# A change to a kernel

A Trainium2 kernel in raw Bass. Each change is traced through the code before it is run; then its result is given, and at the end why.

## The inputs

From the reference program:

~~~python
kernel_name = 'mk_macaron_d1_jaxref_r8_386d3d'
_drawn_inputs = setup_inputs
def setup_inputs(seed: int=0):
    np.random.seed(seed)
    _w = jnp.asarray
    def _L0_attn_setup():
        import jax, jax.numpy as jnp
        import numpy as np
        HEADS = 16
        DIM_HEADS = 64
        NUM_BUCKETS = 32
        MAX_DISTANCE = 128
        def _relative_position_bucket(rel_pos, num_buckets=NUM_BUCKETS, max_distance=MAX_DISTANCE):
            n = jnp.maximum(-rel_pos, 0)
            max_exact = num_buckets // 2
            is_small = n < max_exact
            nf = jnp.maximum(n, 1).astype(jnp.float32)
            val_if_large = max_exact + (jnp.log(nf / max_exact) / np.log(max_distance / max_exact) * (num_buckets - max_exact)).astype(jnp.int32)
            val_if_large = jnp.minimum(val_if_large, num_buckets - 1)
            return jnp.where(is_small, n, val_if_large)
        key = jax.random.key(seed)
        ks = jax.random.split(key, 6)
        B, N, D = (2, 256, 128)
        inner = HEADS * DIM_HEADS
        x = jax.random.normal(ks[0], (B, N, D), dtype=jnp.float32)
        Wq = jax.random.normal(ks[1], (D, inner), dtype=jnp.float32) * 0.02
        Wkv = jax.random.normal(ks[2], (D, 2 * DIM_HEADS), dtype=jnp.float32) * 0.02
        Wout = jax.random.normal(ks[3], (inner, D), dtype=jnp.float32) * 0.02
        bout = jnp.zeros((D,), dtype=jnp.float32)
        rel_emb = jax.random.normal(ks[4], (NUM_BUCKETS, HEADS), dtype=jnp.float32) * 0.02
        return {'x': x, 'Wq': Wq, 'Wkv': Wkv, 'Wout': Wout, 'bout': bout, 'rel_emb': rel_emb}
    _L0_attn_in = _L0_attn_setup()
    def _L0_ffn_setup():
        import jax, jax.numpy as jnp
        import numpy as np
        E = 8
        K = 2
        D = 128
        key = jax.random.key(seed)
        k0, k1, k2, k3 = jax.random.split(key, 4)
        x = jax.random.normal(k0, (2, 256, D), dtype=jnp.float32)
        gate_w = jax.random.normal(k1, (D, E), dtype=jnp.float32) * 0.02
        fc_w = jax.random.normal(k2, (E, D, 4 * D), dtype=jnp.float32) * 0.02
        proj_w = jax.random.normal(k3, (E, 4 * D, D), dtype=jnp.float32) * 0.02
        return {'x': x, 'gate_w': gate_w, 'fc_w': fc_w, 'proj_w': proj_w}
    _L0_ffn_in = _L0_ffn_setup()
    _d = {'L0_attn_x': _L0_attn_in['x'], 'L0_attn_Wq': _L0_attn_in['Wq'], 'L0_attn_Wkv': _L0_attn_in['Wkv'], 'L0_attn_Wout': _L0_attn_in['Wout'], 'L0_attn_bout': _L0_attn_in['bout'], 'L0_attn_rel_emb': _L0_attn_in['rel_emb'], 'L0_ffn_gate_w': _L0_ffn_in['gate_w'], 'L0_ffn_fc_w': _L0_ffn_in['fc_w'], 'L0_ffn_proj_w': _L0_ffn_in['proj_w']}
    _x0 = _d['L0_attn_x']
    _d['L0_attn_x'] = jax.random.normal(jax.random.fold_in(jax.random.key(seed), 1), (8, 512, 128), dtype=_x0.dtype)
    del _x0
    return _d
def setup_inputs(seed=0):
    import zlib
    import numpy as np
    out = dict(_drawn_inputs(seed))
    spreads = {'L0_attn_bout': (0.0, 0.1)}
    factors = {'L0_attn_Wq': 8.0, 'L0_attn_Wkv': 3.43, 'L0_attn_Wout': 3.478, 'L0_attn_rel_emb': 8.0}
    for name, (base, spread) in spreads.items():
        noise = np.random.default_rng([zlib.crc32(name.encode()), seed]).standard_normal(out[name].shape)
        drawn = base * np.exp(spread * noise) if base else spread * noise
        out[name] = jnp.asarray(drawn.astype(out[name].dtype))
    for name, factor in factors.items():
        out[name] = (out[name] * factor).astype(out[name].dtype)
    return out
~~~

## The kernel

This version passes the check below. Parts that the changes do not touch are left out, as marked.

~~~python
from contextlib import ExitStack
import math
import numpy as np
import concourse.bass as bass
from concourse import mybir
P = 128
D = 128
BATCH, SEQ = 8, 512
TILES = BATCH * SEQ // P
E, TOPK, F = 8, 2, 512
FC = F // P
ETILES = TILES * TOPK + E
PAIRS = TILES * TOPK
H, DH = 16, 64
HG, NG = 4, 4
QT = SEQ // P
# ... lines 17 to 20 left out
W = D + 2
NOWHERE = 1.0e5
# ... lines 23 to 33 stand in the diff
BF16 = mybir.dt.bfloat16
I32 = mybir.dt.int32
ALU = mybir.AluOpType
ACT = mybir.ActivationFunctionType
AX = mybir.AxisListType.X
ds = bass.ds
# ... lines 40 to 53 left out
def build(nc, x, Wq, Wkv, Wout, bout, rel_emb, gate_w, fc_w, proj_w, out):
    ctx = ExitStack()
    with ctx:
        def sb(name, shape, dt=F32):
            return ctx.enter_context(nc.sbuf_tensor(name, shape, dt))
        def sem(name):
            return ctx.enter_context(nc.semaphore(name))
        xn_dram = nc.dram_tensor("xn_dram", [ROWS, D], F32).ap()
        slot_dram = nc.dram_tensor("slot_dram", [E * ROWS + P, W], F32).ap()
        y1_dram = nc.dram_tensor("y1_dram", [ETILES * P, D], F32).ap()
        y2_dram = nc.dram_tensor("y2_dram", [TILES * P * TOPK, D], F32).ap()
        ROW = SEQ + P
        bias_dram = nc.dram_tensor("bias_dram", [H, P, ROW], F32).ap()
        x_sb = sb("x_sb", [P, TILES, D])
        ident = sb("ident", [P, P])
        ones_bf = sb("ones_bf", [P, P], BF16)
        before = sb("before", [P, P], BF16)
        iota_p = sb("iota_p", [P, P])
        pair_val = sb("pair_val", [P, TOPK])
        tile_val = sb("tile_val", [P, PAIRS])
        rev8 = sb("rev8", [P, E])
        tile_start = sb("tile_start", [P, ETILES])
        gate_sb = sb("gate_sb", [P, E])
# ... lines 77 to 82 left out
        bias_tab = sb("bias_tab", [P, H, SEQ])
        stats = sb("stats", [P, TILES, 6])
        lnt = sb("lnt", [P, 6, TILES])
        mean = sb("mean", [P, TILES])
        rstd = sb("rstd", [P, TILES])
        gw1 = sb("gw1", [P, TILES])
        gw2 = sb("gw2", [P, TILES])
# ... lines 90 to 97 left out
        with ffn:
            def fb(name, shape, dt=F32):
# ... lines 100 to 106 stand in the diff
            ohb = fb("ohb", [P, TILES, E], BF16)
            top = fb("top", [P, 4, TILES])
            scan = fb("scan", [P, 2, 16 + TILES, E])
# ... lines 110 to 115 left out
            pos = fb("pos", [P, PAIRS])
            posi = fb("posi", [P, 2, PAIRS], I32)
            posf = fb("posf", [P, 2, PAIRS])
            tilef = fb("tilef", [P, PAIRS])
            in_tile = fb("in_tile", [P, PAIRS, P], BF16)
            which = fb("which", [P, PAIRS, 2, ETILES], BF16)
# ... lines 122 to 127 left out
            wtmp = fb("wtmp", [P, 2, TILES])
            xr = fb("xr", [P, 4, W])
            rvt = fb("rvt", [P, ETILES])
# ... lines 131 to 148 stand in the diff
            def ab(name, shape, dt=F32):
                return att.enter_context(nc.sbuf_tensor(name, shape, dt))
            yg = ab("yg", [P, QT, TOPK, D])
# ... lines 152 to 157 left out
            prob = [ab(f"prob{n}", [P, HG, (n % QT + 1) * P]) for n in range(8)]
            negmax = ab("negmax", [P, 8])
            lsum = ab("lsum", [P, 8, HG])
            rsum = ab("rsum", [P, 8, HG])
# ... lines 162 to 175 left out
            idx2 = ab("idx2", [P, TOPK, 2 * QT], I32)
        bank = [ctx.enter_context(nc.psum_tensor(f"bank{i}", [P, 512], F32)) for i in range(8)]
        x_in = [sem(f"x_in{i}") for i in range(4)]
# ... lines 179 to 184 stand in the diff
        ln_ln = sem("ln_ln")
# ... lines 186 to 192 stand in the diff
        y1_out = [sem(f"y1_out{i}") for i in range(4)]
        yg_in = [sem(f"yg_in{q}") for q in range(QT)]
        yg_first, yg_done = sem("yg_first"), sem("yg_done")
        lg_diff, lg_exp, hot_done, prefix_ps, onehot_done, inv_ps, route_done = (
            sem(n) for n in ("lg_diff", "lg_exp", "hot_done", "prefix_ps", "onehot_done", "inv_ps", "route_done"))
        xrT_ps, xrT_done, up_ps, gelu_done, y_ps, yo_done = (
            sem(n) for n in ("xrT_ps", "xrT_done", "up_ps", "gelu_done", "y_ps", "yo_done"))
# ... lines 200 to 210 left out
        weights_done, pool_comb, pool_combined = sem("weights_done"), sem("pool_comb"), sem("pool_combined")
        xa_done, misc_ps, misc_hi, misc_free, proj_ps, proj_done, s_ps, s_done, exp_done, rsum_done, norm_done = (
# ... lines 213 to 226 left out
        def carried(eng):
            eng.wait_ge(const_done, carriers[eng])
        def on(k, lag):
            return 0 <= k - lag < ETILES
# ... lines 231 to 237 stand in the diff
        def earlier(b, n, k):
            return (b, n - k) if n >= k else (b - 1, n - k + NU)
        def attention_tasks():
            tasks = {}
            def task(name, cost, needs, takes=None, frees=None, banks=1):
                tasks[name] = (cost, needs, takes and (takes, banks), frees if frees is None or type(frees[0]) is tuple else (frees, 0))
            for b in range(BATCH):
# ... lines 245 to 260 left out
                for g in range(NG):
                    for c in range(2):
                        b2, g2 = (b, g - 2) if g >= 2 else (b - 1, g - 2 + NG)
                        task(("Q", b, g, c), {"pe": 0.7}, [("xTl", b), ("S", b2, g2 * QT + QT - 1, c)], "front")
                        task(("QH", b, g, c), {"act": 0.5}, [("Q", b, g, c), ("S", b2, g2 * QT + QT - 1, c)])
                        task(("QL", b, g, c), {"dve": 0.6}, [("QH", b, g, c)], None, ("Q", b, g, c))
# ... lines 267 to 285 stand in the diff
                    task(("YA", b, n), {"dve": 0.25}, [("Y", b, n), ("BO", b)])
                for q in range(QT):
# ... lines 288 to 319 left out
        def wanted_at(task):
            kind, b = task[0], task[1]
            at = b * PERIOD
            if kind in ("V2", "A2", "I2", "H2", "W2", "W3", "P2", "B2"):
                return pre_at(GROUPS[b], kind) + (task[2] if kind in ("H2", "B2") else 0)
            if kind in ("T2", "C2", "L2", "G2"):
                group = [group for group in GROUPS if PIECES[b][0] in group][0]
                return pre_at(group, kind) - (group[-1] - PIECES[b][-1])
            if kind in ("ST", "X2", "SC"):
                group = [group for group in GROUPS if b in group][0]
                return pre_at(group, kind) - (group[-1] - b)
            if kind in ("S", "TTR", "EXP", "R", "N"):
                g, t = divmod(task[2], QT)
                weight = [S_FIX + x + 1 for x in range(QT)]
                part = 1.0 if len(task) < 4 else (task[3] + 0.25) / 2 if kind == "S" else (task[3] + 0.5) / HG
                passed = sum(weight[:t]) + weight[t] * part
                return at + (g - LEAD) * GROUP + GROUP * passed / sum(weight) + {"S": 0.0, "TTR": 0.2, "EXP": 0.4, "R": 0.5, "N": 0.6}[kind]
            if kind in ("T", "TC", "AV", "O", "Y", "YA"):
                n = task[2]
                last = at + blk(n, n % QT)
                if kind in ("T", "TC"):
                    return at + blk(n, task[3]) + (0.3 if kind == "TC" else 0.0)
                return last + {"AV": 2.0, "O": 2.3, "Y": 2.8, "YA": 3.1}[kind]
            if kind in ("Q", "QH", "QL"):
                return at + (task[2] - LEAD) * GROUP - 2.1 + 0.6 * task[3] + {"Q": 0.0, "QH": 0.1, "QL": 0.2}[kind]
            if kind in ("GA", "CB"):
                return at - LEAD * GROUP + {"GA": -22.0, "CB": -15.0}[kind] + task[2]
            return at - LEAD * GROUP + {"LS": -12.0, "LA": -11.0, "K": -0.7, "KH": -0.6, "KL": -0.5, "xT": -6.0, "xTh": -5.9, "xTl": -5.8, "LN": -8.0, "BO": -7.9,
                                        "V": 5.0, "VC": 5.2}[kind]
        def attention_order():
# ... lines 350 to 361 left out
            for k in tasks:
                if not missing[k]:
# ... lines 364 to 369 stand in the diff
                    if busy[e] > now:
                        continue
                    can = [k for k, when in ready[e].items() if when <= now and
# ... lines 373 to 380 stand in the diff
                    left -= 1
                    busy[e] = now + cost[e]
# ... lines 383 to 404 left out
        ORDER, BANK_OF, TAKEN_FROM = attention_order()
        def counted(engine, kinds, each=1):
            out, total = {}, 0
            for k in ORDER[engine]:
                if k[0] in kinds:
                    total += each(k) if callable(each) else each
                    out[k] = total
            return out
        MISC_PS, S_PS, PT_PS = counted("pe", ("xT", "K", "V", "Q")), counted("pe", ("S",), 2), counted("pe", ("T",))
        AV_PS, PROJ_PS = counted("pe", ("AV",)), counted("pe", ("Y",))
        MISC_HI = counted("act", ("xTh", "KH", "QH"))
        V_DONE, EXP_DONE, OT_DONE = counted("act", ("VC",)), counted("act", ("EXP",)), counted("act", ("O",))
# ... lines 417 to 423 stand in the diff
        def group_of(t):
            return [t in group for group in GROUPS].index(True)
# ... lines 426 to 474 left out
        def _(sp):
            xt = x.rearrange("b (t p) d -> p (b t) d", p=P)
            sp.dma_start(x_sb[:, 0:8, :], xt[:, 0:8, :]).then_inc(x_in[0], 16)
            sp.dma_start(gate_sb[:], gate_w).then_inc(small_in, 16)
            for i in range(1, 4):
# ... lines 480 to 492 stand in the diff
                sp.dma_start(y1_dram[n * P:(n + 1) * P, :], yo[:, n % 4, :]).then_inc(y1_out[n % 4], 16)
            def ffn_sp(r):
                if r == 0:
                    xd = xn_dram.rearrange("(t p) d -> p t d", p=P)
# ... lines 497 to 503 stand in the diff
                sp.wait_ge(route_done, r + 1)
                if r:
                    for z in range(2):
                        sp.wait_ge(slot_out[z], 16 * PAIRS // 2)
                for n in range(ETILES):
                    if r:
                        if n >= 4:
                            sp.wait_ge(xrT_ps, ETILES + n - 3)
                        sp.reg_load(slot_row, rowi[0:1, n:n + 1])
                        row = sp.snap(slot_row, min_val=0, max_val=E * ROWS)
                        if n >= 4:
                            sp.wait_ge(sidx_done, n - 3)
# ... lines 516 to 521 stand in the diff
                    return
                for s in range(4):
                    sp.wait_ge(scattered[s], 4 * ETILES)
                yd = y2_dram.rearrange("(t p k) d -> p t (k d)", p=P, k=TOPK)
                for gi in range(4):
                    sp.dma_start(yc[:, gi, :, :], yd[:, 4 * gi:4 * gi + 4, :]).then_inc(y2_in[gi], 16)
# ... lines 528 to 533 left out
            def fill_sp():
                rows = slot_dram.rearrange("(p r) w -> p r w", p=P)
# ... lines 536 to 554 left out
        def _(gp):
# ... lines 556 to 562 left out
            g.affine_select(out=before[:], in_=before[:], compare_op=ALU.is_gt, fill=0.0,
                            base=0, pattern=[[1, P]], channel_multiplier=-1).then_inc(const_done, 1)
            iota = dict(allow_small_or_imprecise_dtypes=True)
            g.iota(iota_p[:], pattern=[[1, P]], base=0, channel_multiplier=0, **iota).then_inc(const_done, 1)
            g.iota(pair_val[:], pattern=[[1, TOPK]], base=1, channel_multiplier=2, **iota).then_inc(const_done, 1)
            g.iota(tile_val[:], pattern=[[0, TOPK], [1, TILES]], base=0, channel_multiplier=0, **iota).then_inc(const_done, 1)
# ... lines 569 to 574 stand in the diff
            g.memset(fill[:, 0:D], 0.0).then_inc(early_const, 1)
# ... lines 576 to 581 stand in the diff
            for z in range(2):
                g.dma_start(wo_sb[z * DH:(z + 1) * DH, :, :, :].rearrange("p g c d -> p (g c) d"), wo_rows[z]).then_inc(wa_in, 16)
            g.dma_start(embT[:], rel_emb.rearrange("k h -> h k"), allow_slow_non_contiguous=True).then_inc(wa_in, 16)
            g.dma_start(bout_sb[:], bout.rearrange("(a d) -> a d", a=1).to_broadcast([P, D])).then_inc(wa_in, 16)
            gp.wait_ge(wa_in, 96)
            gp.wait_ge(split_hi, 4)
            for low, raw, high in ((wqs[:, 1, :], rawq, wqs[:, 0, :]),
                                   (wks[:, 1, 0:DH], rawkv[:, 0:DH], wks[:, 0, 0:DH]),
                                   (wks[:, 1, DH:P], rawkv[:, 0:DH], wks[:, 0, 0:DH]),
# ... lines 591 to 602 stand in the diff
                k0 = r * ETILES
# ... lines 604 to 636 left out
            def attention_pool():
                for k in ORDER["pool"]:
# ... lines 639 to 653 left out
                    elif kind == "SC":
# ... lines 655 to 657 left out
                        if t == 0:
                            gp.wait_ge(fill_done, 16 * FILLS)
                        j = t % (2 * QT)
                        for c in range(TOPK):
                            g.indirect_dma_start(out=slot_dram, in_=slot[:, j, :], in_offset=None,
                                                 out_offset=bass.IndirectOffsetOnAxis(ap=idx2[:, c, j:j + 1], axis=0),
                                                 ).then_inc(slot_out[half(t)], 16)
# ... lines 665 to 673 stand in the diff
        def _(act):
            a = nc.scalar
            def ln_act(index, own):
                act.wait_ge(ln_var, index + 1)
                a.activation(lnt[:, 3, own], lnt[:, 2, own], ACT.Ln, bias=eps_t[:, 0:1]).then_inc(ln_ln, 1)
# ... lines 679 to 690 stand in the diff
                a.activation(wks[:, 0, DH:P], rawkv[:, 0:DH], ACT.Copy).then_inc(split_hi, 1)
                a.activation(wvs[:, 0, :], rawkv[:, DH:P], ACT.Copy).then_inc(split_hi, 1)
                act.wait_ge(lg_diff, 1)
                a.activation(wtmp[:, 1, :], wtmp[:, 0, :], ACT.Exp).then_inc(lg_exp, 1)
# ... lines 695 to 761 left out
        def _(dve):
            v = nc.vector
            carrier(dve)
            def step_done(ins):
                vstep[0] += 1
                ins.then_inc(dstep, 1)
                dve.wait_ge(dstep, vstep[0])
            def async_done(ins):
                vstep[0] += 1
                ins.then_inc(dstep, 1)
            def waited():
                dve.wait_ge(dstep, vstep[0])
# ... lines 774 to 780 left out
            def variance(done, index, own):
                waited()
                me, m2e, mo, m2o = (stats[:, own, s] for s in (1, 2, 4, 5))
                async_done(v.tensor_tensor(lnt[:, 0, own], me, mo, ALU.add))
                async_done(v.tensor_tensor(lnt[:, 1, own], me, mo, ALU.subtract))
                async_done(v.tensor_tensor(lnt[:, 5, own], m2e, m2o, ALU.add))
                waited()
                async_done(v.tensor_scalar(mean[:, own], lnt[:, 0, own], 0.5, None, ALU.mult))
                step_done(v.scalar_tensor_tensor(out=lnt[:, 3, own], in0=lnt[:, 1, own], scalar=D / 4.0, in1=lnt[:, 1, own],
                                                 op0=ALU.mult, op1=ALU.mult))
                step_done(v.tensor_tensor(lnt[:, 5, own], lnt[:, 5, own], lnt[:, 3, own], ALU.add))
                v.tensor_scalar(lnt[:, 2, own], lnt[:, 5, own], 1.0 / D, None, ALU.mult).then_inc(done, 1)
                dve.wait_ge(done, index + 1)
            def inverse_deviation(done, index, own):
                dve.wait_ge(done, 2 * index + 2)
                y = lnt[:, 4, own]
                step_done(v.tensor_tensor(lnt[:, 0, own], y, y, ALU.mult))
                step_done(v.scalar_tensor_tensor(out=lnt[:, 1, own], in0=lnt[:, 2, own], scalar=EPS, in1=lnt[:, 0, own],
                                                 op0=ALU.add, op1=ALU.mult))
                step_done(v.tensor_scalar(lnt[:, 0, own], lnt[:, 1, own], -0.5, 1.5, ALU.mult, ALU.add))
                step_done(v.tensor_tensor(rstd[:, own], y, lnt[:, 0, own], ALU.mult))
            def bias_row():
                dve.wait_ge(wa_in, 96)
                async_done(v.memset(brow[:, SEQ:], MASKED))
                for k, n0, n1 in bucket_runs():
                    async_done(v.tensor_scalar(brow[:, SEQ - n1:SEQ - n0], embT[:, k:k + 1].to_broadcast([H, n1 - n0]),
                                               DH ** 0.5, None, ALU.mult))
                waited()
                v.engine_nop().then_inc(brow_done, 1)
# ... lines 810 to 830 stand in the diff
                cur = 0
# ... lines 832 to 853 left out
                async_done(v.tensor_scalar(posi[:, 1, :], posi[:, 0, :], 7, None, ALU.logical_shift_right))
                waited()
# ... lines 856 to 887 stand in the diff
                                                 op0=ALU.mult, op1=ALU.add))
                step_done(v.tensor_scalar(invt[:, 1, :], invt[:, 0, :], -1.0, 0.0, ALU.add, ALU.max))
# ... lines 890 to 895 stand in the diff
                step_done(v.tensor_scalar(cnti[:], cnt[:], float(P - 1), None, ALU.add))
# ... lines 897 to 919 left out
                dve.wait_ge(route_done, 2)
# ... lines 921 to 941 stand in the diff
                dve.wait_ge(w1_in, 16 * (r + 1))
# ... lines 943 to 978 left out
            def attention_dve():
                for k in ORDER["dve"]:
# ... lines 981 to 1095 left out
                        v.tensor_tensor_reduce(out=prob[n % 8][:, h, :], in0=BANK_OF["S", b, n, h // 2][h % 2][:, 0:w],
                                               in1=bias_tab[:, HG * (n // QT) + h, SEQ - w:SEQ], scale=-1.0, scalar=3.4e38,
                                               op0=ALU.add, op1=ALU.min,
                                               accum_out=negmax[:, i % 8:i % 8 + 1]).then_inc(s_done, 1)
# ... lines 1100 to 1103 left out
                    elif kind == "TC":
                        _, _, n, jj = k
# ... lines 1106 to 1109 left out
                    elif kind == "YA":
                        _, _, n = k
                        dve.wait_ge(proj_ps, PROJ_PS["Y", b, n])
                        if n < QT:
                            dve.wait_ge(bout_done, BOUT["BO", b])
# ... lines 1115 to 1117 left out
                        v.tensor_tensor(xt, xt, BACK_BANK[n % 2][:, 2 * P:2 * P + D], ALU.add).then_inc(proj_done, 1)
                    elif kind == "ST":
# ... lines 1120 to 1126 stand in the diff
            ffn_dve(1)
# ... lines 1128 to 1135 stand in the diff
                return t_.matmul(dst, lo, mh, start=False, stop=last)
            expert = [pe.alloc_register(f"expert{i}") for i in range(4)]
            def expert_of(s):
# ... lines 1139 to 1157 stand in the diff
                hot = ohb[:].rearrange("p t e -> p (t e)")
# ... lines 1159 to 1166 stand in the diff
            def ffn_pe(r):
                if r == 0:
# ... lines 1169 to 1173 left out
                for k in range(LAST):
# ... lines 1175 to 1181 left out
                    if on(k, 3):
# ... lines 1183 to 1187 left out
                        for c in range(FC):
                            ins = t_.matmul(bank[2 + n % 2][:, c * P:(c + 1) * P], w1t[:, n % 2, c * P:(c + 1) * P], xrT[:, n % 2, :],
                                            start=True, stop=True)
                        ins.then_inc(up_ps, 1)
                    if on(k, 4):
# ... lines 1193 to 1197 left out
                        for c in range(FC):
                            ins = t_.matmul(bank[6 + n % 2][:, 0:D], hT[:, n % 2, c * P:(c + 1) * P],
# ... lines 1200 to 1202 left out
            def attention_pe():
                for k in ORDER["pe"]:
# ... lines 1205 to 1209 left out
                    if kind == "T2":
                        pe.wait_ge(xn2_done, max(XN2_DONE["X2", t] for t in PIECES[b]))
                        for q, t in enumerate(PIECES[b]):
                            ins = t_.transpose(out[:, q * P:(q + 1) * P], slot[:, t % (2 * QT), 0:D], ident[:])
                        ins.then_inc(xnT2_ps, 1)
                    elif kind == "L2":
                        pe.wait_ge(xnT2_sb, XNT2_SB["C2", b])
                        for q in range(len(PIECES[b])):
                            ins = t_.matmul(out[:, q * E:(q + 1) * E], xnT2[:, q * P:(q + 1) * P], gate_sb[:], start=True, stop=True)
# ... lines 1219 to 1309 left out
~~~

## The check

Each version is built for the chip and then run in the instruction-level simulator with its race detector on. The run must end, and the outputs must be finite and agree with the reference within bounds. A version can fail by a data race, a semaphore race, a deadlock, NaN or inf, wrong values, a read of memory that it has not written, or a refusal by the build. The simulator fills memory that was never written with NaN and refuses most reads of bytes that still belong to an earlier tile.

## Change 1, to the kernel above

~~~diff
--- before.py
+++ after.py
@@ -23,11 +23,14 @@
 GROUPS = [range(0, 8), range(8, 16), range(16, 24), range(24, 28), range(28, 30), range(30, 32)]
 PIECES = [range(t, min(t + QT, group[-1] + 1)) for group in GROUPS for t in group[::QT]]
 FILLS = 17
+BIAS_OUT, BIAS_IN = 16, 8
 MASKED = -3.0e38
 GROUP = QT * (QT + 1) // 2
 PERIOD = NG * GROUP + 2
-LEAD = 0.7
+LEAD = 1.1
 S_FIX = 1.1
+ARRAY = {"S": "rows", "AV": "columns"}
+SWITCH, STAY = 0.15, 1.0
 HOP = {"same": 0.12, "other": 0.07, "pe": 0.22, "landing": 3.0}
 F32 = mybir.dt.float32
 F32R = mybir.dt.float32r
@@ -100,7 +103,6 @@
                 return ffn.enter_context(nc.sbuf_tensor(name, shape, dt))
             yo = fb("yo", [P, 4, D])
             xngT = fb("xngT", [P, 2, 4 * P])
-            lg = fb("lg", [P, TILES, E])
             lg2 = fb("lg2", [P, TILES, E])
             eq = fb("eq", [P, TILES, E])
             oh = fb("oh", [P, TOPK, TILES, E])
@@ -131,18 +133,24 @@
             rowf = fb("rowf", [P, ETILES])
             rowi = fb("rowi", [P, ETILES], I32)
             xrT = fb("xrT", [P, 2, P])
-            hg = fb("hg", [P, 2, F])
-            ecmp = hg[:].rearrange("p a f -> p (a f)")[:, 0:ETILES * E].rearrange("p (t e) -> p t e", e=E)
             hT = fb("hT", [P, 2, F])
+            ecmp = hT[:].rearrange("p a f -> p (a f)")[:, 0:ETILES * E].rearrange("p (t e) -> p t e", e=E)
+            brow_buf = fb("brow_buf", [H, SEQ + P])
+            gate_c = fb("gate_c", [P, E])
+            shift = fb("shift", [P, TILES])
+            iota_b = fb("iota_b", [P, P], BF16)
+            start_b = fb("start_b", [P, ETILES], BF16)
             w1_sb = fb("w1_sb", [P, E, F])
             w1t = fb("w1t", [P, 2, F])
-            xn = in_tile[:].bitcast(F32).rearrange("p a b -> p (a b)").rearrange("p (t d) -> p t d", d=D)
+            early = bias_tab[:].rearrange("p h s -> p (h s)")
+            xn = early[:, 0:TILES * D].rearrange("p (t d) -> p t d", d=D)
             yc = in_tile[:].bitcast(F32).rearrange("p a b -> p (a b)").rearrange(
                 "p (u q d) -> p u q d", u=4, q=4)
-            rawq = which[:, 0:28, :, :].bitcast(F32).rearrange("p a b c -> p (a b c)")[:, 0:H * DH]
+            rawq = early[:, TILES * D:TILES * D + H * DH]
             rawkv = xr[:, 0, 0:D]
             embT = fb("embT", [H, BUCKETS])
-            brow = hg[0:H, :, :].rearrange("p a f -> p (a f)")[:, 0:SEQ + P]
+            brow = brow_buf[:]
+            mean_w = yo[:, 0, :]
             ffn_end = nc.sbuf_base
         att = ExitStack()
         with att:
@@ -179,6 +187,7 @@
         w2_in, wa_in, small_in = sem("w2_in"), sem("wa_in"), sem("small_in")
         w1_in, w1_tile = sem("w1_in"), sem("w1_tile")
         const_done, split_hi, split_lo = sem("const_done"), sem("split_hi"), sem("split_lo")
+        mean_ps, gate_done, rstd_done = sem("mean_ps"), sem("gate_done"), sem("rstd_done")
         brow_done, brow_out, bias_in = sem("brow_done"), sem("brow_out"), sem("bias_in")
         dstep = sem("dstep")
         vstep = [0]
@@ -186,7 +195,7 @@
         ln_var = sem("ln_var")
         ln_done = sem("ln_done")
         xn_done, xnT_ps, xnT_sb, logit_ps = (sem(n) for n in ("xn_done", "xnT_ps", "xnT_sb", "logit_ps"))
-        place_done, tiles_done, pool_onehot = sem("place_done"), sem("tiles_done"), sem("pool_onehot")
+        place_done = sem("place_done")
         xn_out = sem("xn_out")
         gathered = [sem(f"gathered{i}") for i in range(4)]
         scattered = [sem(f"scattered{i}") for i in range(4)]
@@ -231,7 +240,7 @@
         NU = NG * QT
         NB = NG * QT * (QT + 1) // 2
         BACK_BANK = [bank[5], bank[6]]
-        FREE_BANKS = {"front": [bank[0], bank[1], bank[2], bank[3], bank[7]], "turned": [bank[4]]}
+        FREE_BANKS = {"front": [bank[0], bank[1], bank[2], bank[3]], "turned": [bank[4], bank[7]]}
         def blk(n, jj):
             g, t = divmod(n, QT)
             return g * (QT * (QT + 1) // 2) + t * (t + 1) // 2 + jj
@@ -267,19 +276,19 @@
                 for n in range(NU):
                     g, t = divmod(n, QT)
                     for c in range(2):
-                        task(("S", b, n, c), {"pe": (0.45, 0.45, 0.6, 0.78)[t]},
+                        task(("S", b, n, c), {"pe": (0.34, 0.34, 0.5, 0.66)[t]},
                              [("KL", b), ("QL", b, g, c), ("T", *earlier(b, n, 8), t)], "front", None, 2)
                     for h in range(HG):
                         task(("TTR", b, n, h), {"dve": (0.28, 0.41, 0.55, 0.68)[t]}, [("S", b, n, h // 2), ("EXP", *earlier(b, n, 2), h)],
                              None, (("S", b, n, h // 2), h % 2))
                         task(("EXP", b, n, h), {"act": (0.385, 0.49, 0.6, 0.71)[t]}, [("TTR", b, n, h), ("R", *earlier(b, n, 8))])
                     task(("R", b, n), {"dve": 0.12}, [("EXP", b, n, h) for h in range(HG)] + [("N", *earlier(b, n, 8))])
-                    task(("N", b, n), {"pool": (1.04, 1.9, 2.75, 3.6)[t]}, [("R", b, n)])
+                    task(("N", b, n), {"pool": (1.25, 2.1, 2.95, 3.8)[t]}, [("R", b, n)])
                     for jj in range(t + 1):
                         task(("T", b, n, jj), {"pe": 0.44}, [("N", b, n)], "turned")
                         task(("TC", b, n, jj), {"act": 0.48, "dve": 0.6}, [("T", b, n, jj), ("AV", *ring_user(b, n, jj))],
                              None, ("T", b, n, jj))
-                    task(("AV", b, n), {"pe": 0.47 * (t + 1) + 0.2}, [("TC", b, n, jj) for jj in range(t + 1)] +
+                    task(("AV", b, n), {"pe": 0.43 * (t + 1) + 0.05}, [("TC", b, n, jj) for jj in range(t + 1)] +
                          ([("VC", b)] if n == 0 else []) + [("YA", *earlier(b, n, 2))])
                     task(("O", b, n), {"act": 0.36}, [("AV", b, n), ("Y", *earlier(b, n, 2))])
                     task(("Y", b, n), {"pe": 0.45}, [("O", b, n)])
@@ -364,6 +373,7 @@
                     for e in known[k]:
                         ready[e][k] = 0.0
             now = 0.0
+            form = "whole"
             left = len(tasks)
             while left:
                 for e in order:
@@ -373,8 +383,11 @@
                            (tasks[k][2] is None or sum(x[0] <= now for x in free[tasks[k][2][0]]) >= tasks[k][2][1])]
                     if not can:
                         continue
-                    k = min(can, key=wanted_at)
+                    k = min(can, key=lambda x: wanted_at(x) + (STAY if e == "pe" and ARRAY.get(x[0], "whole") != form else 0.0))
                     cost, _, takes, frees = tasks[k]
+                    if e == "pe" and ARRAY.get(k[0], "whole") != form:
+                        form = ARRAY.get(k[0], "whole")
+                        cost = {"pe": cost["pe"] + SWITCH}
                     for other in cost:
                         del ready[other][k]
                     order[e].append(k)
@@ -417,7 +430,7 @@
         PT_ACT, PT_DVE = counted("act", ("TC",)), counted("dve", ("TC",))
         MISC_FREE, S_DONE, RSUM = counted("dve", ("xTl", "KL", "QL")), counted("dve", ("TTR",)), counted("dve", ("R",))
         XA_DONE, PROJ_DONE = counted("dve", ("LN",), QT), counted("dve", ("YA",))
-        NORM, BOUT = counted("pool", ("N",)), counted("pool", ("BO",))
+        NORM, BOUT = counted("pool", ("N",), 2), counted("pool", ("BO",))
         YG_DONE = counted("dve", ("CB",), 2)
         XN2_DONE = counted("dve", ("X2",))
         XNT2_PS, XNT2_SB, LOGIT2_PS, LOGIT2_SB = counted("pe", ("T2",)), counted("act", ("C2",)), counted("pe", ("L2",)), counted("dve", ("G2",))
@@ -480,13 +493,20 @@
                 sp.dma_start(x_sb[:, 8 * i:8 * i + 8, :], xt[:, 8 * i:8 * i + 8, :]).then_inc(x_in[i], 16)
             sp.dma_start(w1_sb[:], fc_w.rearrange("e d f -> d e f")).then_inc(w1_in, 16)
             sp.dma_start(w2_sb[:], proj_w.rearrange("e (c p) d -> p e c d", p=P)).then_inc(w2_in, 16)
-            def bias_sp():
-                sp.wait_ge(brow_done, 1)
-                sp.dma_start(bias_dram, brow.unsqueeze(1).to_broadcast([H, P, ROW])).then_inc(brow_out, 16)
-                sp.wait_ge(brow_out, 16)
-                src = bass.AP(tensor=bias_dram.tensor, offset=bias_dram.offset + P - 1,
-                              ap=[[ROW - 1, P], [P * ROW, H], [1, SEQ]])
-                sp.dma_start(bias_tab[:], src).then_inc(bias_in, 16)
+            def bias_out_sp(i):
+                if i == 0:
+                    sp.wait_ge(brow_done, 1)
+                own = slice(i * P // BIAS_OUT, (i + 1) * P // BIAS_OUT)
+                sp.dma_start(bias_dram[:, own, :], brow.unsqueeze(1).to_broadcast([H, P // BIAS_OUT, ROW])).then_inc(brow_out, 16)
+            def bias_in_sp(i):
+                if i == 0:
+                    sp.wait_ge(brow_out, 16 * BIAS_OUT)
+                    sp.wait_ge(xn_out, 64)
+                    sp.wait_ge(split_lo, 4)
+                h0, n = i * H // BIAS_IN, H // BIAS_IN
+                src = bass.AP(tensor=bias_dram.tensor, offset=bias_dram.offset + P - 1 + h0 * P * ROW,
+                              ap=[[ROW - 1, P], [P * ROW, n], [1, SEQ]])
+                sp.dma_start(bias_tab[:, h0:h0 + n, :], src).then_inc(bias_in, 16)
             slot_row = sp.alloc_register("slot_row")
             def y1_out_sp(n):
                 sp.wait_ge(yo_done, n + 1)
@@ -497,7 +517,6 @@
                     with sp.Fori(0, TILES // 8) as i:
                         sp.wait_ge(xn_done, i * 8 + 8)
                         sp.dma_start(xd[:, ds(i * 8, 8), :], xn[:, ds(i * 8, 8), :]).then_inc(xn_out, 16)
-                    bias_sp()
                 if r:
                     sp.wait_ge(proj_done, BATCH * NU)
                     sp.dma_start(w1_sb[:], fc_w.rearrange("e d f -> d e f")).then_inc(w1_in, 16)
@@ -516,6 +535,10 @@
                         sp.dma_start(xr[:, n % 4, :], slot_dram[ds(row, P), :]).then_inc(xr_in[n % 4], 16)
                     if r == 0 and n >= 7:
                         y1_out_sp(n - 7)
+                    if r == 0 and n % 2 == 0 and 0 <= n - 8 < 2 * BIAS_OUT:
+                        bias_out_sp((n - 8) // 2)
+                    if r == 0 and n % 2 == 0 and 0 <= n - 16 - 2 * BIAS_OUT < 2 * BIAS_IN:
+                        bias_in_sp((n - 16 - 2 * BIAS_OUT) // 2)
                 if r == 0:
                     for n in range(ETILES - 7, ETILES):
                         y1_out_sp(n)
@@ -569,6 +592,7 @@
             g.iota(rev8[:], pattern=[[-1, E]], base=E, channel_multiplier=0, **iota).then_inc(const_done, 1)
             g.iota(tile_start[:], pattern=[[P, ETILES]], base=0, channel_multiplier=0, **iota).then_inc(const_done, 1)
             g.memset(eps_t[:], EPS).then_inc(const_done, 1)
+            g.memset(mean_w, 1.0 / D).then_inc(const_done, 1)
             g.iota(id_row[:], pattern=[[2 * P, TILES]], base=0, channel_multiplier=2, **iota).then_inc(early_const, 1)
             g.iota(first_row[:], pattern=[[ROWS, E]], base=0, channel_multiplier=0, **iota).then_inc(early_const, 1)
             g.iota(run[:], pattern=[[ROWS, E]], base=0, channel_multiplier=0, **iota).then_inc(early_const, 1)
@@ -576,6 +600,7 @@
             g.memset(fill[:, D:W], NOWHERE).then_inc(early_const, 1)
             g.memset(scan[:, :, 0:17, :], 0.0).then_inc(const_done, 1)
             g.memset(escan[:, :, 0:5], 0.0).then_inc(const_done, 1)
+            gp.wait_ge(x_in[3], 16)
             g.dma_start(rawq, Wq).then_inc(wa_in, 16)
             g.dma_start(rawkv, Wkv).then_inc(wa_in, 16)
             wo_rows = Wout.rearrange("(c z p) d -> z p c d", z=2, p=DH)
@@ -591,12 +616,6 @@
                                    (wvs[:, 1, :], rawkv[:, DH:P], wvs[:, 0, :])):
                 g.tensor_tensor(out=low, in0=raw, in1=high.bitcast(F32), op=ALU.subtract).then_inc(split_lo, 1)
             def first_lists_pool():
-                for c in range(TOPK):
-                    own = slice(c * TILES, (c + 1) * TILES)
-                    gp.wait_ge(tiles_done, c + 1)
-                    g.tensor_tensor(out=which[:, own, 1, :], in0=which[:, own, 0, :],
-                                    in1=tile_val[:, own].unsqueeze(2).to_broadcast([P, TILES, ETILES]),
-                                    op=ALU.mult).then_inc(pool_onehot, 1)
                 gp.wait_ge(xn_out, 64)
                 gp.wait_ge(route_done, 1)
             def ffn_pool(r):
@@ -665,9 +684,11 @@
                     elif kind == "N":
                         _, _, n = k
                         gp.wait_ge(rsum_done, RSUM["R", b, n])
-                        pv = prob[n % 8][:]
-                        g.tensor_tensor(out=pv, in0=pv, in1=rsum[:, n % 8, :].unsqueeze(2).to_broadcast([P, HG, (n % QT + 1) * P]),
-                                        op=ALU.mult).then_inc(norm_done, 1)
+                        for c in range(2):
+                            hs = slice(2 * c, 2 * c + 2)
+                            pv = prob[n % 8][:, hs, :]
+                            g.tensor_tensor(out=pv, in0=pv, in1=rsum[:, n % 8, hs].unsqueeze(2).to_broadcast([P, 2, (n % QT + 1) * P]),
+                                            op=ALU.mult).then_inc(norm_done, 1)
             attention_pool()
             ffn_pool(1)
         @block.scalar
@@ -679,12 +700,14 @@
                 act.wait_ge(ln_ln, 2 * index + 1)
                 a.activation(lnt[:, 4, own], lnt[:, 3, own], ACT.Exp, scale=-0.5).then_inc(ln_ln, 1)
             def first_lists_act():
-                act.wait_ge(const_done, 13)
+                act.wait_ge(const_done, 14)
+                for i in range(TILES // 4):
+                    act.wait_ge(xnT_ps, i + 1)
+                    a.activation(xngT[:, i % 2, :], bank[i % 2][:], ACT.Copy).then_inc(xnT_sb, 1)
                 ln_act(0, slice(0, TILES))
-                with act.Fori(0, TILES // 8) as i:
-                    for u in range(2):
-                        act.wait_ge(xnT_ps, i * 2 + (u + 1))
-                        a.activation(xngT[:, u, :], bank[u][:], ACT.Copy).then_inc(xnT_sb, 1)
+                act.wait_ge(rstd_done, 1)
+                for t in range(TILES):
+                    a.activation(xn[:, t, :], x_sb[:, t, :], ACT.Identity, scale=rstd[:, t:t + 1], bias=shift[:, t:t + 1]).then_inc(xn_done, 1)
                 act.wait_ge(wa_in, 96)
                 a.activation(wqs[:, 0, :], rawq, ACT.Copy).then_inc(split_hi, 1)
                 a.activation(wks[:, 0, 0:DH], rawkv[:, 0:DH], ACT.Copy).then_inc(split_hi, 1)
@@ -810,21 +833,24 @@
             def first_lists():
                 bc = lambda t: t.unsqueeze(2).to_broadcast([P, TILES, E])
                 dve.wait_ge(logit_ps, TILES)
-                step_done(v.tensor_copy(lg[:].rearrange("p t e -> p (t e)"), bank[2][:, 0:TILES * E]))
+                lg = bank[2][:, 0:TILES * E].rearrange("p (t e) -> p t e", e=E)
                 rev = rev8[:].unsqueeze(1).to_broadcast([P, TILES, E])
                 src = lg
                 for c in range(TOPK):
-                    step_done(v.tensor_reduce(out=top[:, c, :], in_=src[:], op=ALU.max, axis=AX))
-                    step_done(v.tensor_tensor(eq[:], src[:], bc(top[:, c, :]), ALU.is_equal))
+                    step_done(v.tensor_reduce(out=top[:, c, :], in_=src, op=ALU.max, axis=AX))
+                    step_done(v.tensor_tensor(eq[:], src, bc(top[:, c, :]), ALU.is_equal))
                     step_done(v.tensor_tensor(eq[:], eq[:], rev, ALU.mult))
                     step_done(v.tensor_reduce(out=top[:, 2 + c, :], in_=eq[:], op=ALU.max, axis=AX))
                     step_done(v.tensor_tensor(oh[:, c, :, :], rev, bc(top[:, 2 + c, :]), ALU.is_equal))
                     if c == 0:
-                        step_done(v.scalar_tensor_tensor(out=lg2[:], in0=oh[:, 0, :, :], scalar=MASKED, in1=lg[:],
+                        step_done(v.scalar_tensor_tensor(out=lg2[:], in0=oh[:, 0, :, :], scalar=MASKED, in1=lg,
                                                          op0=ALU.mult, op1=ALU.add))
-                        src = lg2
+                        src = lg2[:]
                 v.tensor_tensor(ohb[:], oh[:, 0, :, :], oh[:, 1, :, :], ALU.add).then_inc(hot_done, 1)
-                v.tensor_tensor(wtmp[:, 0, :], top[:, 1, :], top[:, 0, :], ALU.subtract).then_inc(lg_diff, 1)
+                async_done(v.tensor_tensor(wtmp[:, 0, :], top[:, 1, :], top[:, 0, :], ALU.subtract))
+                inverse_deviation(ln_ln, 0, slice(0, TILES))
+                v.scalar_tensor_tensor(out=shift[:], in0=mean[:], scalar=-1.0, in1=rstd[:], op0=ALU.mult, op1=ALU.mult).then_inc(rstd_done, 1)
+                v.tensor_tensor(wtmp[:, 0, :], wtmp[:, 0, :], rstd[:], ALU.mult).then_inc(lg_diff, 1)
                 dve.wait_ge(prefix_ps, 1)
                 tot = bank[3][:, 0:TILES * E].rearrange("p (t e) -> p t e", e=E)
                 step_done(v.tensor_copy(scan[:, 0, 17:16 + TILES, :], tot[:, 0:TILES - 1, :]))
@@ -856,32 +882,17 @@
                 step_done(v.tensor_scalar(posi[:, 0, :], posi[:, 0, :], P - 1, None, ALU.bitwise_and))
                 v.tensor_copy(posf[:], posi[:]).then_inc(place_done, 1)
                 dve.wait_ge(place_done, 1)
-                dve.wait_ge(xn_out, 64)
-                async_done(v.tensor_tensor(tilef[:], pos[:], posf[:, 0, :], ALU.subtract))
-                dve.wait_ge(split_lo, 4)
-                waited()
-                choices = [slice(c * TILES, (c + 1) * TILES) for c in range(TOPK)]
-                for own in choices:
-                    v.tensor_tensor(which[:, own, 0, :], tile_start[:].unsqueeze(1).to_broadcast([P, TILES, ETILES]),
-                                    tilef[:, own].unsqueeze(2).to_broadcast([P, TILES, ETILES]),
-                                    ALU.is_equal).then_inc(tiles_done, 1)
-                for c, own in enumerate(choices):
-                    async_done(v.tensor_tensor(in_tile[:, own, :], iota_p[:].unsqueeze(1).to_broadcast([P, TILES, P]),
-                                               posf[:, 0, own].unsqueeze(2).to_broadcast([P, TILES, P]), ALU.is_equal))
-                    waited()
-                    dve.wait_ge(pool_onehot, c + 1)
-                    v.tensor_scalar(which[:, own, 0, :], which[:, own, 0, :], pair_val[:, c:c + 1], None,
+                step_done(v.tensor_tensor(tilef[:], pos[:], posf[:, 0, :], ALU.subtract))
+                for j in range(PAIRS):
+                    c, t = divmod(j, TILES)
+                    v.tensor_scalar(in_tile[:, j, :], iota_b[:], posf[:, 0, j:j + 1], None, ALU.is_equal)
+                    v.tensor_scalar(which[:, j, 0, :], start_b[:], tilef[:, j:j + 1], pair_val[:, c:c + 1], ALU.is_equal, ALU.mult)
+                    v.tensor_scalar(which[:, j, 1, :], start_b[:], tilef[:, j:j + 1], tile_val[:, j:j + 1], ALU.is_equal,
                                     ALU.mult).then_inc(onehot_done, 1)
-                dve.wait_ge(brow_out, 16)
                 step_done(v.tensor_tensor(ecmp, tile_start[:].unsqueeze(2).to_broadcast([P, ETILES, E]),
                                           ends[:].unsqueeze(1).to_broadcast([P, ETILES, E]), ALU.is_ge))
                 step_done(v.tensor_reduce(out=etf[:], in_=ecmp[:, :, 0:E - 1], op=ALU.add, axis=AX))
                 async_done(v.tensor_copy(etile[:], etf[:]))
-                dve.wait_ge(lg_exp, 1)
-                step_done(v.tensor_scalar(wtmp[:, 0, :], wtmp[:, 1, :], 2.0, 2.0, ALU.mult, ALU.add))
-                step_done(v.reciprocal(gw1[:], wtmp[:, 0, :]))
-                v.tensor_tensor(gw2[:], gw1[:], wtmp[:, 1, :], ALU.mult).then_inc(weights_done, 1)
-                dve.wait_ge(weights_done, 1)
                 dve.wait_ge(inv_ps, 1)
                 step_done(v.tensor_copy(inv[:].rearrange("p a b -> p (a b)"), bank[5][:, 0:2 * ETILES]))
                 step_done(v.scalar_tensor_tensor(out=invt[:, 0, :], in0=inv[:, 1, :], scalar=2.0 * P, in1=inv[:, 0, :],
@@ -890,6 +901,11 @@
                 step_done(v.tensor_copy(gidx[:], invt[:, 1, :]))
                 v.tensor_scalar(gidx[:], gidx[:], 1, None, ALU.logical_shift_right).then_inc(route_done, 1)
                 dve.wait_ge(route_done, 1)
+                dve.wait_ge(lg_exp, 1)
+                step_done(v.tensor_scalar(wtmp[:, 0, :], wtmp[:, 1, :], 2.0, 2.0, ALU.mult, ALU.add))
+                step_done(v.reciprocal(gw1[:], wtmp[:, 0, :]))
+                v.tensor_tensor(gw2[:], gw1[:], wtmp[:, 1, :], ALU.mult).then_inc(weights_done, 1)
+                dve.wait_ge(weights_done, 1)
             def second_lists():
                 step_done(v.memset(escan[:, :, 0:5], 0.0))
                 step_done(v.tensor_tensor(cnt[:], run[:], first_row[:], ALU.subtract))
@@ -921,21 +937,18 @@
             w1_expert = dve.alloc_register("w1_expert")
             def ffn_dve(r):
                 if r == 0:
-                    everything = slice(0, TILES)
+                    dve.wait_ge(const_done, 14)
+                    async_done(v.tensor_copy(iota_b[:], iota_p[:]))
+                    async_done(v.tensor_copy(start_b[:], tile_start[:]))
                     for i in range(4):
                         dve.wait_ge(x_in[i], 16)
                         statistics(range(8 * i, 8 * i + 8))
-                    variance(ln_var, 0, everything)
-                    inverse_deviation(ln_ln, 0, everything)
-                    dve.wait_ge(const_done, 13)
-                    with dve.Fori(0, TILES // 8) as i:
-                        for u in range(8):
-                            t = i * 8 + u
-                            v.tensor_scalar(xn[:, ds(t, 1), :].rearrange("p a d -> p (a d)"),
-                                            x_sb[:, ds(t, 1), :].rearrange("p a d -> p (a d)"),
-                                            mean[:, ds(t, 1)], rstd[:, ds(t, 1)], ALU.subtract, ALU.mult).then_inc(xn_done, 1)
+                        if i == 0:
+                            dve.wait_ge(mean_ps, 1)
+                            v.tensor_tensor(gate_c[:], gate_sb[:], bank[7][:, 0:E], ALU.subtract).then_inc(gate_done, 1)
+                    variance(ln_var, 0, slice(0, TILES))
+                    first_lists()
                     bias_row()
-                    first_lists()
                 else:
                     second_lists()
                 k0 = r * ETILES
@@ -1120,7 +1133,7 @@
                         dve.wait_ge(proj_done, PROJ_DONE["YA", b // QT, NU - QT + b % QT])
                         statistics([b])
             ffn_dve(0)
-            dve.wait_ge(bias_in, 16)
+            dve.wait_ge(bias_in, 16 * BIAS_IN)
             dve.wait_ge(early_const, 5)
             attention_dve()
             dve.wait_ge(proj_done, BATCH * NU)
@@ -1128,8 +1141,7 @@
         @block.tensor
         def _(pe):
             t_ = nc.tensor
-            pe.wait_ge(const_done, 13)
-            pe.wait_ge(small_in, 16)
+            pe.wait_ge(const_done, 14)
             def three(dst, hi, lo, mh, ml, first=True, last=True):
                 t_.matmul(dst, hi, mh, start=first, stop=False)
                 t_.matmul(dst, hi, ml, start=False, stop=False)
@@ -1139,19 +1151,25 @@
                 return pe.snap(expert[s % 4], min_val=0, max_val=E - 1)
             def first_lists_pe():
                 def transposes(gi, u):
-                    pe.wait_ge(xn_done, gi * 4 + 4)
+                    if gi % 2 == 0:
+                        pe.wait_ge(x_in[gi // 2], 16)
                     for q in range(4):
-                        ins = t_.transpose(bank[u][:, q * P:(q + 1) * P], xn[:, gi * 4 + q, :], ident[:])
+                        ins = t_.transpose(bank[u][:, q * P:(q + 1) * P], x_sb[:, gi * 4 + q, :], ident[:])
                     ins.then_inc(xnT_ps, 1)
                 def logits(gi, u):
                     pe.wait_ge(xnT_sb, gi + 1)
                     for q in range(4):
-                        t_.matmul(bank[2][:, (gi * 4 + q) * E:(gi * 4 + q + 1) * E], xngT[:, u, q * P:(q + 1) * P], gate_sb[:],
+                        t_.matmul(bank[2][:, (gi * 4 + q) * E:(gi * 4 + q + 1) * E], xngT[:, u, q * P:(q + 1) * P], gate_c[:],
                                   start=True, stop=True).then_inc(logit_ps, 1)
                 groups = TILES // 4
                 for gi in range(groups + 1):
                     if gi < groups:
                         transposes(gi, gi % 2)
+                    if gi == 0:
+                        pe.wait_ge(small_in, 16)
+                        t_.matmul(bank[7][:, 0:E], mean_w, gate_sb[:], start=True, stop=True).then_inc(mean_ps, 1)
+                    if gi == 1:
+                        pe.wait_ge(gate_done, 1)
                     if gi > 0:
                         logits(gi - 1, (gi - 1) % 2)
                 pe.wait_ge(hot_done, 1)
@@ -1159,8 +1177,8 @@
                 t_.matmul(bank[3][:, 0:TILES * E], ones_bf[:], hot, start=True, stop=True)
                 t_.matmul(bank[4][:, 0:TILES * E], before[:], hot, start=True, stop=True).then_inc(prefix_ps, 1)
                 for c in range(PAIRS):
-                    if c % TILES == 0:
-                        pe.wait_ge(onehot_done, c // TILES + 1)
+                    if c % 8 == 0:
+                        pe.wait_ge(onehot_done, c + 8)
                     ins = t_.matmul(bank[5][:, 0:2 * ETILES], in_tile[:, c, :], which[:, c, :, :].rearrange("p a b -> p (a b)"),
                                     start=(c == 0), stop=(c == PAIRS - 1))
                 ins.then_inc(inv_ps, 1)
~~~

### Trace

1. Hunks in order.
- Constants `BIAS_OUT, BIAS_IN = 16, 8`; `LEAD`, `ARRAY`, `SWITCH`, `STAY` and task costs alter the attention order.
- `lg` is removed. `hg` is removed and `ecmp` aliases `hT`. New: `brow_buf`, `gate_c`, `shift`, `iota_b`, `start_b`. `xn` and `rawq` move into `bias_tab`; `mean_w` is `yo[:, 0, :]`.
- Semaphores `mean_ps`, `gate_done`, `rstd_done` come; `tiles_done`, `pool_onehot` go.
- `bank[7]` moves from "front" to "turned".
- `NORM` counts 2 per task; Pool's "N" is two instructions.
- SP: `bias_sp` splits into 16 stores and 8 loads inside the `n` loop.
- Pool: memset of `mean_w` on `const_done`; wait on `x_in[3]`; the one-hot product leaves.
- ACT: `xngT` copies unrolled and moved first; ACT now writes `xn`.
- DVE: logits read from `bank[2]`; `inverse_deviation`, `shift` and the `wtmp` scaling enter `first_lists`; one-hots per pair; the weights block moves last; `gate_c`; `bias_row` after `first_lists`.
- PE: transposes read `x_sb`; mean matmul into `bank[7]`; `onehot_done` waits every 8 pairs.

2. Counts. `const_done` gains one increment, and the three printed waits go from 13 to 14; the `carriers` values are left out. `xn_out` gets 4 trips × 16 = 64. `brow_out` gets 16 × 16 = 256 = `16 * BIAS_OUT`. `bias_in` gets 8 × 16 = 128 = `16 * BIAS_IN`. All three waits ask for the full total, so no partial sum of DMAs in flight meets them. `norm_done` gets 2 per task, and `NORM` holds the cumulative value after the second.

3. SP loop, `ETILES` = 72. `bias_out_sp` fires at n = 8, 10, …, 38 with i = 0 to 15, rows 8i to 8i+8. `bias_in_sp` fires at n = 48, …, 62 with i = 0 to 7, two heads each. Highest element inside the last head: 127 + 127·639 + 511 = 81791, below 128·640 = 81920, in bounds. Can `sp.wait_ge(brow_done, 1)` at n = 8 block a cycle? `bias_row()` runs on DVE before its expert loop and needs only `wa_in` at 96, which Pool issues after `x_in[3]`. No cycle forms.

4. Aliases in `bias_tab`. `xn` takes elements 0 to 4095 and `rawq` 4096 to 5119 of 8192: disjoint. The loads overwrite both. `sp.wait_ge(xn_out, 64)` covers the DMA reads of `xn`, which followed `xn_done`. `sp.wait_ge(split_lo, 4)` covers Pool's reads of `rawq`, and Pool waited on `split_hi` at 4, which covers ACT's reads. Both aliases are closed.

5. ACT and PE on banks 0, 1. The transposes of gi = 2 overwrite `bank[0]`; `logits(0)` precedes them and holds `pe.wait_ge(xnT_sb, 1)`, so copy 0 has finished. At gi = 7, `logits(5)` waited for `xnT_sb` at 6, covering copy 5 from `bank[1]`. Copy i = 2 overwrites `xngT[:, 0, :]`, read by `logits(0)`; it waits for `xnT_ps` at 3, raised by transposes issued after `logits(0)`. The Trainium skill, "TensorE: Matmul & The Clock Gate", states that matmuls start and end in program order, which closes this.

6. `gate_c`. The mean matmul follows `const_done` at 14 and `small_in`. DVE reads `bank[7]` and `gate_sb` after `dve.wait_ge(mean_ps, 1)`, one PSUM input. PE reads `gate_c` after `gate_done`. `yo[:, 0, :]` is first rewritten in the expert loop, downstream of `mean_ps`. Arithmetic: x·(W − column mean) equals (x − mean)·W, and the positive `rstd` keeps the ranking; the difference is scaled afterwards.

7. Cycle check in the first phase. ACT: 8 copies, then `ln_var` at 1, then `rstd_done`. DVE: `gate_done` after statistics 0, `variance` raises `ln_var`, then `logit_ps` at 32, then `ln_ln` at 2. The logits need only the copies and `gate_done`, both earlier than any wait on DVE's later lines. The chain ends. Reads of `bank[2]` come after all 32 matmuls, each with a single PSUM tensor input.

8. The new tail: `wtmp[:, 0, :]` is written under `async_done`. `inverse_deviation` then runs four `step_done`, each waiting for the whole `vstep[0]`, so the subtraction and `rstd` are complete before `shift` and the multiply read them. ACT reads `rstd` and `shift` after `rstd_done`; `x_sb` landed before DVE's statistics. ACT reads `wtmp[:, 0, :]` after `lg_diff`. The moved weights block overwrites it after `dve.wait_ge(lg_exp, 1)`, so that reuse holds.

9. One-hot loop. `iota_b` holds 0 to 127, exact in bf16. `start_b` holds 128·k for k up to 71, seven significant bits, exact. Both copies are counted in `vstep` and covered by the first `waited()` in `variance`. `tilef` has `step_done`, `posf` has `place_done`. PE waits: c = 0 needs 8, c = 32 needs 40, c = 56 needs 64, the total of 64 increments. Do the first two writes of each trip, which carry no increment, complete before the count rises? The increment rides on the third instruction of the same engine. The Trainium skill, "PSUM — Partial Sum Buffer", calls the VectorE queue strict FIFO and says engine-attached updates fire on completion. The three outputs are disjoint and none reads another, so the increment on the last one covers the trip. bf16 inputs with two fp32 pointer scalars share a scalar dtype, as required.

10. Removed waits. `xn_out`, `split_lo` and `brow_out` on DVE guarded the old aliases of `in_tile`, `which` and `hg`. `in_tile` and `which` now have no earlier user. `ecmp` (576 elements of 1024) sits in `hT`, whose expert-loop writer is left out; its input `up_ps` depends on gathers after `route_done`, which DVE raises after the `ecmp` reduction. `rawkv` in `xr[:, 0, 0:D]` also leaned on `split_lo`: Pool's subtractions precede its gathers on the same queue, and the waits before those gathers are left out. Any remaining use of `hg` or `lg` in `ffn_act` or `second_lists` is likewise not printed.

11. Banks and order. "front" keeps 4 banks against a demand of 2 per "S"; "turned" has 2. The counts follow `ORDER`, and the waits that use `BANK_OF` and `TAKEN_FROM` are left out, as is any wait between the last use of `bank[7]` and a first "T".

12. Space per partition: minus 1024 (`lg`) and 4096 (`hg`), plus 2560 + 32 + 128 + 256 + 144 = 3120 bytes. The net is 2000 bytes less.

13. Weighing. No printed line yields a certain fault: counts agree, no cycle forms, the arithmetic is equivalent. Possible faults, ranked: a race report on the two uncounted one-hot writes or on `rawkv` against the first gather into `xr`; then a race from the new attention order in unprinted lines. The riskiest new access is the bias load over `xn` and `rawq`, closed by `sp.wait_ge(xn_out, 64)` and `sp.wait_ge(split_lo, 4)`. The forecast is a pass, with a data race the likeliest alternative.

Verdict before the run: it passes the check (chance of passing: 62 in 100).

### Result

The version failed with a data race.

~~~text
RaceCondition: Single-core race (core 0)
WRITE(xr) without proper synchronization with prior op READ(xr) which is Pool instruction #33, but this WRITE is only synchronized with Pool instructions through #24. The current op is SDMA packets on SWDGE queue 0 (qPoolDynamic) engines 0,1,2,3,4,5,6,7,8,9,10,11,12,13,14,15 (#6 on engine 0).
Prior Instruction I-1075 :  PL TensorTensor out=[dt.float32r@wks_set+192:[[256, 128], [1, 64]]] in=[dt.float32@xr_set:[[520, 128], [1, 64]], dt.float32@wks_set:[[256, 128], [1, 64]]] op=AluOpType.subtract  update:S[split_lo]++1
Current Instruction I-1081 :  PL DMACopy out=[dt.float32@xr_set:[[520, 128], [1, 128]]] in=[dt.float32@xn_dram_set:[[128, 4096], [1, 128]], dt.int32@gidx_set:[[72, 128], [1, 1]], R[Pool_last_index_1079]] queue=qPoolDynamic mode=Copy oob_is_err=True cce_op=AluOpType.bypass single_packet=False ant_dge_precooked=False  update:S[gathered0]+=16
~~~

## Trying a fix

Step 10 found it: `rawkv` leaned on DVE's removed `split_lo` wait. I-1075, Pool #33, reads `xr` and gather I-1081 writes it, synchronized only through #24. The race detector does not take queue order to complete the read; here Pool is to await `split_lo` at 4 before the gathers are issued.

~~~diff
--- before.py
+++ after.py
@@ -616,4 +616,5 @@
                                    (wvs[:, 1, :], rawkv[:, DH:P], wvs[:, 0, :])):
                 g.tensor_tensor(out=low, in0=raw, in1=high.bitcast(F32), op=ALU.subtract).then_inc(split_lo, 1)
+            gp.wait_ge(split_lo, 4)
             def first_lists_pool():
                 gp.wait_ge(xn_out, 64)
~~~

Four subtractions raise `split_lo` to exactly 4, so the new wait covers every Pool read of `rawkv` before any gather. Those increments precede the wait on Pool and depend on nothing later, so no deadlock arises. No space or count changes. SP's `split_lo` wait already orders the bias loads, and DVE inherits it through `bias_in`. A second race hidden behind the first, in the new attention order or unprinted lines, remains the main risk. Chance of passing: 80 in 100.

The patched version passed the check.

The pass confirms that the missing wait was the fault and that no other race shows in the simulator; the patched version was not run on a chip. The wait cures it: Pool issues nothing further until all four subtractions are complete. The rest of change 1 stays. The message reports that the read was not ordered before the write, not that the two overlapped in the run. Nor must the wait stand on Pool itself: a `split_lo` wait on another engine, ahead of an increment that Pool awaits before the gather, would also order the two.

## Why change 1 failed

A DMA write needs a semaphore path from an earlier compute read of its destination, or an explicit drain after it where the read is on the issuing engine; that queue order alone does not serve comes from the message. Before the change, `dve.wait_ge(split_lo, 4)` preceded DVE's increments of `tiles_done` and `route_done`, and Pool waited on both.

An early gather would corrupt the low halves of `wks` or `wvs` (not run).

The trace in hindsight. Step 10 reached the pair and left it open: "Pool's subtractions precede its gathers on the same queue, and the waits before those gathers are left out." Queue order was allowed to stand as partial protection, although the race detector does not take it to order a Pool read before the write of a DMA issued later on that queue. And the waits of `first_lists_pool` are printed: `xn_out` at 64 and `route_done` at 1. Followed back through the printed lines, neither has `split_lo` behind it any more. The rest of `ffn_pool` and some lines of `first_lists` are left out; for those the message decides, since it finds the gather synchronized only through Pool #24. Step 10 did not list the removed `gp.wait_ge(tiles_done, c + 1)` either. Step 13 named this race as possible, yet said "No printed line yields a certain fault" and ranked the bias load as the riskiest access.

The numbers in steps 2, 3, 9 and 12 recount correctly. The other suspects of step 13, the uncounted one-hot writes and the new attention order, stand unchanged in the patched version, which passed the simulator.

To carry over. When a change removes or moves a wait, list every buffer whose reuse depended on it, directly or through later semaphores, and follow the next writer's remaining waits back to the last reader. A DMA's write is not ordered after an earlier compute read of its destination, even one on the engine that issues the DMA, unless a wait on that read's completion, direct or through another engine's semaphore, or, for a read on the issuing engine, an explicit drain, comes before the DMA is issued.
